# A change to a kernel

A Trainium2 kernel in raw Bass. Each change is traced through the code before it is run; then its result is given, and at the end why.

## The inputs

From the reference program:

~~~python
kernel_name = 'mk_metaformer_d1_conv_nchw256_r2_0886f8'
~~~

The reference program's inputs, by name, type and shape:

~~~text
x: float32 [16, 128, 32, 32]
L0_conv_w_qkv: float32 [768, 128]
L0_conv_w_out: float32 [128, 256]
L0_conv_b_out: float32 [128]
L0_ffn_Wr: float32 [128, 8]
L0_ffn_br: float32 [8]
L0_ffn_W1: float32 [8, 128, 128]
L0_ffn_b1: float32 [8, 128]
L0_ffn_g1: float32 [8, 128]
L0_ffn_be1: float32 [8, 128]
L0_ffn_m1: float32 [8, 128]
L0_ffn_v1: float32 [8, 128]
L0_ffn_W2: float32 [8, 128, 128]
L0_ffn_b2: float32 [8, 128]
L0_ffn_g2: float32 [8, 128]
L0_ffn_be2: float32 [8, 128]
L0_ffn_m2: float32 [8, 128]
L0_ffn_v2: float32 [8, 128]
L0_ffn_Wo: float32 [8, 128, 128]
L0_ffn_bo: float32 [8, 128]
~~~

## The kernel

This version passes the check below. Parts that the changes do not touch are left out, as marked.

~~~python
from contextlib import ExitStack
import numpy as np
import concourse.bass as bass
from concourse import mybir
F32 = mybir.dt.float32
F32R = mybir.dt.float32r
ALU = mybir.AluOpType
ACT = mybir.ActivationFunctionType
AX = mybir.AxisListType
IMAGES, C, SIDE = 16, 128, 32
PIXELS = SIDE * SIDE
CHUNKS = PIXELS // 128
# ... lines 13 to 20 left out
CONSTANTS = {MINUS_HALF: -0.5, BN_EPS_K: BN_EPS, ONE_C: 1.0 / C, MINUS_ONE: -1.0}
TWO_MEAN, DIFFERENCE, SQUARES, BETWEEN, MINUS_MEAN, WITHIN, VARIANCE = range(7)
SHIFT, RSTD = range(2)
OF_X, OF_X1 = slice(0, 1), slice(1, 2)
def wait(engine, semaphore, count):
    if not isinstance(count, int) or count > 0:
        engine.wait_ge(semaphore, count)
def at(t, n):
    return isinstance(t, int) and t == n
def metaformer_kernel(nc, x, w_qkv, w_out, b_out, Wr, br, W1, W2, Wo, small, bo, ident_in, heads_in, out):
# ... lines 31 to 36 left out
    LAST_PIECES = [slice(0, BANK), slice(BANK, BANK + 256), slice(BANK + 256, PIXELS)]
    MIDDLE = 6
    CONSTANTS_SET = 8 + len(CONSTANTS)
    x1_dram = nc.dram_tensor("x1_scratch", [IMAGES, C, PIXELS], F32, kind="Internal").ap()
    rows_dram = nc.dram_tensor("rows_scratch", [IMAGES + 4, 1, 3 * PIXELS], F32, kind="Internal").ap()
    route_dram = nc.dram_tensor("route_scratch", [EXPERTS, PIXELS], F32, kind="Internal").ap()
    with ExitStack() as ctx:
# ... lines 44 to 56 left out
        bo_sb = sb("bo_sb", [EXPERTS, C])
        bo_full = sb("bo_full", [EXPERTS, C])
        wr_sb = sb("wr_sb", [C, EXPERTS])
        br_sb = sb("br_sb", [128, EXPERTS])
        feat = sb("feat", [128, CHUNKS, C])
# ... lines 62 to 65 left out
        wqkv_sb = sb("wqkv_sb", [128, 6, C])
        wout_sb = sb("wout_sb", [C, LATENT])
        bout_sb = sb("bout_sb", [C, 1])
        wkT_hi = sb("wkT_hi", [C, LATENT], F32R)
        wkT_lo = sb("wkT_lo", [C, LATENT], F32R)
# ... lines 71 to 76 left out
        xT = sb("xT", [128, CHUNKS, C])
        x1T = sb("x1T", [128, CHUNKS, C])
# ... lines 79 to 82 left out
        x_res = [sb(f"x_res{p}", [C, PIXELS]) for p in range(2)]
        sb("spacer", [128, 56])
        xn_hi = [sb(f"xn_hi{p}", [C, PIXELS], F32R) for p in range(2)]
        xn_lo = [sb(f"xn_lo{p}", [C, PIXELS], F32R) for p in range(2)]
# ... lines 87 to 92 left out
        gT = sb("gT", [C, LATENT])
        y_sb = sb("y_sb", [128, 2, C])
        mT_hi = sb("mT_hi", [C, C], F32R)
        mT_lo = sb("mT_lo", [C, C], F32R)
        xn2T = sb("xn2T", [128, CHUNKS, C])
# ... lines 98 to 100 left out
        st = sb("st", [128, 2, CHUNKS, 6])
        terms = sb("terms", [128, 7, 2, CHUNKS])
        norms = sb("norms", [128, 4, 2, 2, CHUNKS])
        p_tok, p_chan, p_k, p_e, p_g = banks(0, 2), banks(2, 2), banks(4, 2), banks(6, 1), banks(7, 1)
        k_out = [p_k, p_tok]
        p_late = banks(6, 2)
# ... lines 107 to 110 left out
        r0_spread, r_loaded, x_scaled = sem("r0_spread"), sem("r_loaded"), sem("x_scaled")
# ... lines 112 to 114 left out
        in_loaded = [sem(f"in_loaded{r}") for r in range(4)]
# ... lines 116 to 122 left out
        mean_done, wk_centred, w_centred, wout_spread = sem("mean_done"), sem("wk_centred"), sem("w_centred"), sem("wout_spread")
# ... lines 124 to 126 left out
        k_done, tx_done, y_done = sem("k_done"), sem("tx_done"), sem("y_done")
# ... lines 128 to 131 left out
        copy1_done, copy2_done = sem("copy1_done"), sem("copy2_done")
        g_moved, max_done, negmax_done = sem("g_moved"), sem("max_done"), sem("negmax_done")
        rsum_done, y_moved, stats1_done, m_lo_done = sem("rsum_done"), sem("y_moved"), sem("stats1_done"), sem("m_lo_done")
        x1_done, xn_lo_done, stats2_done, norm2_first = sem("x1_done"), sem("xn_lo_done"), sem("stats2_done"), sem("norm2_first")
        stats_done = [stats1_done, stats2_done]
        sums_done, terms_done, var_done = sem("sums_done"), sem("terms_done"), sem("var_done")
        rstd_done, ln_done = sem("rstd_done"), sem("ln_done")
        norm2_middle = sem("norm2_middle")
        norm2_last, feat_done = sem("norm2_last"), sem("feat_done")
        def rounds(engine, step):
            def valid(t):
                return dict(s=t + 3 < IMAGES, n=t + 2 < IMAGES, a=t + 1 < IMAGES, c=t >= 1, f=t >= 2, d=t >= 3)
            for t in range(4):
                step(t, t, **valid(t))
            with engine.Fori(0, 2) as i:
                for t in range(4, 8):
# ... lines 148 to 154 stand in the diff
            return 4 * u - 4 * r + 16
        def stored_count(index, q):
            return 8 * index - 8 * q + 16
        featT = xT[:].rearrange("p n c -> p (n c)")
        logits = sb("logits", [128, CHUNKS, EXPERTS])
        top = sb("top", [128, CHUNKS])
        shifted = sb("shifted", [128, CHUNKS, EXPERTS])
        grown = sb("grown", [128, CHUNKS, EXPERTS])
        total = sb("total", [128, CHUNKS])
        share = sb("share", [128, CHUNKS])
        route = sb("route", [128, EXPERTS, CHUNKS])
        routeT = sb("routeT", [EXPERTS, PIXELS])
        route_rows = heads[0:EXPERTS * CHUNKS, :]
        bias_out = x1T[:].rearrange("p n c -> p (n c)")
        sb("spacer_experts", [128, 104])
        xs_in = [sb(f"xs_in{p}", [C, PIXELS]) for p in range(2)]
        xs_hi = [sb(f"xs_hi{p}", [C, PIXELS], F32R) for p in range(2)]
        xs_lo = [sb(f"xs_lo{p}", [C, PIXELS], F32R) for p in range(2)]
# ... lines 173 to 176 left out
        feat_most = sb("feat_most", [C, PIXELS])
# ... lines 178 to 180 left out
        x_in = [route_all[:, 6], route_all[:, 7], z2_early[0], z2_early[1]]
        x_tokens = [xT[:], as_tokens(4), xs_in[1][:].rearrange("p (n c) -> p n c", c=C), as_tokens(5)]
        x1_tokens = [x1T[:], w_raw[:, 2]]
        def rstd_rows(t):
            return xs_in[0][:] if isinstance(t, int) and t < 4 else w_raw[:, 0].rearrange("p e h -> p (e h)")
# ... lines 186 to 215 left out
        def exists(s):
            return not isinstance(s, int) or 0 <= s < SLOTS
        block = ctx.enter_context(nc.Block())
        @block.sync
        def _(sp):
            sp.dma_start(ident[:], ident_in).then_inc(ident_loaded, 16)
            sp.dma_start(x_in[0][:, 0:BANK], x[0][:, 0:BANK]).then_inc(x0_loaded, 16)
            sp.dma_start(x_in[0][:, BANK:PIXELS], x[0][:, BANK:PIXELS]).then_inc(in_loaded[0], 16)
# ... lines 224 to 228 left out
            sp.dma_start(x_in[1], x[1]).then_inc(in_loaded[1], 16)
# ... lines 230 to 234 left out
            for u in (2, 3):
                sp.dma_start(x_in[u], x[u]).then_inc(in_loaded[u], 16)
            def load_rows(b):
                sp.wait_ge(xs_made, b)
                sp.dma_start(rows[:].rearrange("p (k c) -> p k c", k=2),
                             rows_dram[b + 4].rearrange("o (k c) -> o k c", k=3)[:, 0:3:2, :].to_broadcast([128, 2, PIXELS])
                             ).then_inc(rows_loaded, 16)
            def store_rows(index, q):
                sp.wait_ge(rows_moved, index + 1)
                sp.dma_start(rows_dram[index].rearrange("o (r c) -> (o r) c", c=128), rows_out[q][:]).then_inc(rows_stored[q], 16)
            def step(t, r, s, n, a, c, f, d):
                p = r % 2
                q = 1 - p
                store_rows(t, p)
                if a:
                    sp.wait_ge(rows_stored[p], stored_count(t, p))
                    wait(sp, x_scaled, t)
                    if at(t, 0):
                        sp.wait_ge(by_head_done, 2)
# ... lines 254 to 265 stand in the diff
                    load_rows(0)
                    sp.dma_start(xs_in[0][:], x1_dram[0]).then_inc(xs_loaded[0], 16)
                if at(t, IMAGES - 1):
                    sp.wait_ge(rows_stored[1], stored_count(5, 1))
                    sp.wait_ge(x1_stored[1], 16)
                    sp.wait_ge(g_done, IMAGES - 1)
                    sp.dma_start(xs_in[1][:], x1_dram[1]).then_inc(xs_loaded[1], 16)
                if not isinstance(t, int) or t >= 2:
                    sp.wait_ge(x1t_done, t - 1)
                sp.dma_start(x_res[p][:], x[t]).then_inc(res_loaded[p], 16)
                if c:
                    sp.wait_ge(x1_done, t)
                    sp.dma_start(x1_dram[t - 1], x_res[q][:]).then_inc(x1_stored[q], 16)
                if at(t, IMAGES - 2):
                    load_rows(1)
            rounds(sp, step)
# ... lines 282 to 306 left out
            with sp.Fori(0, IMAGES // 2 - 1) as i:
                for p in range(2):
                    load(2 * i + (2 + p), p)
            sp.wait_ge(out_done, IMAGES - 1)
            sp.dma_start(out[IMAGES - 2], x_res[0][:]).then_inc(out_stored[0], 16)
            sp.wait_ge(out_stored[0], 16 * (IMAGES // 2))
            for n, px in enumerate(LAST_PIECES):
                sp.wait_ge(last_done, n + 1)
                sp.dma_start(out[IMAGES - 1][:, px], x_res[1][:, px]).then_inc(out_stored[n % 2], 16)
            sp.wait_ge(out_stored[0], 16 * (IMAGES // 2 + 2))
            sp.wait_ge(out_stored[1], 16 * (IMAGES // 2))
        @block.tensor
        def _(pe):
            def step(t, r, s, n, a, c, f, d):
                p = r % 2
                q = 1 - p
# ... lines 323 to 330 stand in the diff
                    pe.wait_ge(by_head_moved, 1)
                    turn_rows(-1, 3, p_e)
                    turn_x(2, 2, 1)
                if at(t, 1):
                    pe.wait_ge(w1_shifted, 1)
                    pe.wait_ge(cols_done, 1)
                    spread_scales(p_chan, S2)
                if c:
                    pe.wait_ge(g_moved, t)
                    heads_out()
                if f:
                    pe.wait_ge(x1_done, t - 1)
                    turn(p_chan, lambda n: x_res[p][:, 128 * n:128 * (n + 1)]).then_inc(x1t_done, 1)
                if s and not at(t, 0):
                    turn_x(t + 3, (r + 3) % 4, 2 * t + 1)
                if at(t, IMAGES - 1):
                    pe.wait_ge(exp_done, 2 * t + 1)
                    pe.wait_ge(xs_lo_done, 1)
                    half_layer1(p_k, 0, 0)
                if c:
                    pe.wait_ge(y_moved, t)
# ... lines 352 to 356 left out
                if at(t, IMAGES - 1):
                    half_layer1(p_k, 0, 1).then_inc(l1_done, 1)
                if c:
                    pe.wait_ge(m_lo_done, t)
                    wait(pe, copy2_done, t - 1)
# ... lines 362 to 374 left out
            def turn_x(u, k, exponentials):
                pe.wait_ge(in_loaded[k], in_count(u, k))
                pe.wait_ge(exp_done, exponentials)
                pe.wait_ge(copy1_done, u)
                turn(p_k, lambda n: x_in[k][:, 128 * n:128 * (n + 1)]).then_inc(tx_done, 1)
            def product_by_head(j):
                pe.wait_ge(w_centred, 1)
                pe.wait_ge(wout_spread, j + 1)
                pe.matmul((p_e, p_g)[j], wqkv_sb[:, 4 + j, :], wout_by_head[:, j].rearrange("p h c -> p (h c)"),
                          start=True, stop=True).then_inc(by_head_done, 1)
# ... lines 385 to 391 left out
            def add_m(q):
                for n in range(2):
                    px = slice(BANK * n, BANK * (n + 1))
# ... lines 395 to 398 left out
            def turn_rows(t, k, bank):
                pe.wait_ge(ln_done, t + 3)
                wait(pe, rows_moved, t + 1)
# ... lines 402 to 405 left out
            def keep_running(count):
                for _ in range(count):
                    pe.matmul(p_late[:, 0:128], minus_mean[:], minus_mean[:], start=True, stop=True)
# ... lines 409 to 418 left out
                mm.then_inc(shift_done, 1)
            def shifts_through_wo():
                pe.wait_ge(t2_ready, 1)
                pe.wait_ge(by_head_moved, 2)
                for e in range(EXPERTS):
                    mm = pe.matmul(p_g[0:EXPERTS, 256:384], t2_diag[:].rearrange("p e f -> p (e f)")[:, 8 * e:8 * (e + 1)],
                                   w_raw[:, 2, e, :], start=e == 0, stop=e == EXPERTS - 1)
                mm.then_inc(wo_t2_done, 1)
            def turn(dst, chunk):
                return turn_part(dst, 128, chunk)
            def turn_part(dst, rows, chunk, first=0, last=CHUNKS):
                for n in range(first, last):
                    mm = pe.transpose(dst[0:rows, 128 * n:128 * (n + 1)], chunk(n), ident[:])
                return mm
            def k_half(t, p, j):
                half = slice(128 * j, 128 * (j + 1))
# ... lines 435 to 441 stand in the diff
                        pe.wait_ge(copy1_done, min(t + 3, IMAGES) if isinstance(t, int) else t + 3)
                for n in range(2):
                    px = slice(BANK * n, BANK * (n + 1))
                    if at(t, 0) and (j, n) == (0, 1):
                        pe.wait_ge(xn_lo_done, 1)
                    for w, xs in ((wkT_hi, xn_hi), (wkT_lo, xn_hi), (wkT_hi, xn_lo)):
                        mm = pe.matmul(k_out[j][:, px], w[:, half], xs[p][:, px],
                                       start=w is wkT_hi and xs is xn_hi, stop=xs is xn_lo)
                    mm.then_inc(k_done, 1)
            def turn_e(t, i):
                if i == 0:
                    pe.wait_ge(exp_done, 2 * t + 2)
                    pe.wait_ge(rows_moved, t + 1)
                if i == 3:
                    pe.wait_ge(e_moved, 4 * t + 1)
                for n in range(2):
# ... lines 458 to 462 left out
            def add_g(t, r, i):
# ... lines 464 to 466 left out
                for n in range(2):
                    chunk = 2 * i + n
                    mm = pe.matmul(p_g[:, 0:LATENT], x_tokens[r][:, chunk, :], ekT[:, chunk, :],
# ... lines 470 to 472 left out
            def layer(dst, which, e, hi, lo, first, last):
                for w, part in ((w_hi, hi), (w_lo, hi), (w_hi, lo)):
                    for n in range(2):
                        px = slice(BANK * n, BANK * (n + 1))
# ... lines 477 to 479 left out
            def half_layer1(dst, s, n):
                px = slice(BANK * n, BANK * (n + 1))
# ... lines 482 to 485 left out
            def half_layer2(n):
                px = slice(BANK * n, BANK * (n + 1))
# ... lines 488 to 493 left out
            def layer1(s, k, image):
# ... lines 495 to 497 left out
                wait(pe, h1_lo_done, s - 1)
                layer(z1[k % 2], 0, e, xs_hi[p], xs_lo[p], True, True).then_inc(l1_done, 1)
            def layer2(s, k):
                pe.wait_ge(h1_lo_done, s + 1)
                if isinstance(s, int) and s <= EARLY:
                    wait(pe, z2_moved, s)
# ... lines 504 to 509 left out
            def layer3(s, k, image):
# ... lines 511 to 513 left out
                if isinstance(s, int) and s == L3_LAG:
# ... lines 515 to 517 left out
                if isinstance(s, int) and s == SLOTS - 1 + L3_LAG:
                    for n in range(2):
                        px = slice(BANK * n, BANK * (n + 1))
# ... lines 521 to 525 left out
                else:
                    layer(y, 2, e, h2_hi[r], h2_lo[r], e == 0, e == EXPERTS - 1).then_inc(l3_done, 1)
            pe.wait_ge(const_set, 1)
            keep_running(6)
            pe.wait_ge(ident_loaded, 16)
            pe.wait_ge(x0_loaded, 16)
            turn_part(p_k, 128, lambda n: x_in[0][:, 128 * n:128 * (n + 1)], 0, 4).then_inc(x0_turned, 1)
            pe.wait_ge(in_loaded[0], 16)
            turn_part(p_k, 128, lambda n: x_in[0][:, 128 * n:128 * (n + 1)], 4, CHUNKS).then_inc(tx_done, 1)
            keep_running(5)
            pe.wait_ge(attn_w, 4 * 16)
            for j in range(2):
                mm = pe.transpose(p_chan[:, BANK + 128 * j:BANK + 128 * (j + 1)],
                                  wout_sb[:, 128 * j:128 * (j + 1)], ident[:])
            mm.then_inc(wT_done, 1)
            pe.wait_ge(wk_centred, 1)
# ... lines 542 to 555 stand in the diff
            pe.wait_ge(g_moved, IMAGES)
            heads_out()
            pe.wait_ge(x1_done, IMAGES - 1)
            half_layer1(p_k, 1, 0)
            half_layer1(p_k, 1, 1).then_inc(l1_done, 1)
            pe.wait_ge(y_moved, IMAGES)
            turn_rows(IMAGES, 0, p_g)
            for j in range(2):
                mm = pe.matmul(p_g[:, 256:384], wqkv_sb[:, j, :], y_sb[:, j, :], start=j == 0, stop=j == 1)
            mm.then_inc(m_done, 1)
            pe.wait_ge(copy2_done, IMAGES - 1)
            half_layer2(0)
            pe.wait_ge(m_lo_done, IMAGES)
            add_m(1)
            half_layer2(1).then_inc(l2_done, 1)
            pe.wait_ge(x1_done, IMAGES)
            turn(p_late, lambda n: x_res[1][:, 128 * n:128 * (n + 1)]).then_inc(x1t_done, 1)
# ... lines 573 to 576 left out
            layer1_into(p_k, 2)
            pe.wait_ge(feat_done, IMAGES - 1)
            turn(p_chan, lambda n: feat[:, n, :]).then_inc(turned, 1)
            pe.wait_ge(rows_moved, IMAGES + 3)
            layer1_into(p_late, 3)
            layer2(2, 2)
            pe.wait_ge(feat_most_moved, 1)
            pe.wait_ge(norm2_first, IMAGES - SHARED)
            pe.wait_ge(norm2_middle, 1)
            pe.wait_ge(norm2_last, IMAGES)
            turn(p_chan, lambda n: xn2T[:, n, :]).then_inc(last_turned, 1)
            pe.wait_ge(h1_lo_done, 3)
            layer1_into(p_k, 4)
            pe.wait_ge(h1_lo_done, 4)
            pe.wait_ge(feat_moved, 1)
            for n in range(CHUNKS):
                mm = pe.matmul(p_late[:, EXPERTS * n:EXPERTS * (n + 1)], featT[:, 128 * n:128 * (n + 1)], wr_sb[:], start=True, stop=True)
# ... lines 594 to 599 left out
            turn(p_late, lambda n: route[:, 0, n:n + 1].to_broadcast([128, 128])).then_inc(spread, 1)
            pe.wait_ge(h1_lo_done, 5)
            turn(p_k, lambda n: route[:, 1, n:n + 1].to_broadcast([128, 128])).then_inc(spread, 1)
            pe.wait_ge(z2_moved, EARLY)
            turn(p_tok, lambda n: route[:, 2, n:n + 1].to_broadcast([128, 128])).then_inc(spread, 1)
# ... lines 605 to 611 left out
            layer1_into(p_late, 5)
# ... lines 613 to 627 left out
        def _(act):
            def expert_weights_high(k):
                nc.scalar.copy(w_hi[:, k].rearrange("p e h -> p (e h)"),
                               w_raw[:, k].rearrange("p e h -> p (e h)")).then_inc(w_hi_done, 1)
            def step(t, r, s, n, a, c, f, d):
                p = r % 2
                q = 1 - p
                if c:
                    act.wait_ge(g_done, t)
                    wait(act, y_done, t - 1)
                    nc.scalar.copy(gT[:], p_g[:, 0:LATENT]).then_inc(g_moved, 1)
# ... lines 639 to 643 left out
                if at(t, 0):
                    move_by_head(1)
                    copy_x(2, 2)
                if f:
                    act.wait_ge(x1t_done, t - 1)
                    wait(act, norm2_last, t - 3)
                    if at(t, 3):
                        act.wait_ge(w_split, 1)
                    nc.scalar.copy(x1_tokens[p], p_chan.rearrange("p (n c) -> p n c", c=C)).then_inc(copy2_done, 1)
                if c:
                    act.wait_ge(m_done, t)
                    wait(act, mx_done, t - 1)
                    nc.scalar.copy(mT_hi[:], p_g[:, 256:384]).then_inc(m_hi_done, 1)
                move_e(t, r, 0)
                move_e(t, r, 1)
                if s and not at(t, 0):
                    copy_x(t + 3, (r + 3) % 4)
                if at(t, IMAGES - 2):
                    first_xs_high(0)
                if at(t, IMAGES - 1):
                    h1_high(0, 0, p_k)
                    norm2_high(t - 3, q)
                if a and not at(t, 0):
                    high_part(t, (r + 1) % 4, q)
# ... lines 668 to 675 stand in the diff
                    act.wait_ge(w1_shifted, 1)
                    expert_weights_high(0)
# ... lines 678 to 688 stand in the diff
                nc.scalar.copy(xn_hi[q][:], x_in[k]).then_inc(xn_hi_done, 1)
            def norm2_high(image, q):
                act.wait_ge(ln_done, image + 6)
                act.wait_ge(feat_done, image)
                k = (image + 3) % 4
                for n in range(norm2_split(image)):
                    ins = nc.scalar.activation(xn2T[:, n, :], x1_tokens[q][:, n, :], ACT.Identity,
                                               bias=norms[:, k, SHIFT, 1, n:n + 1], scale=norms[:, k, RSTD, 1, n:n + 1])
                ins.then_inc(norm2_first, 1)
            def move_by_head(j):
                act.wait_ge(by_head_done, j + 1)
                nc.scalar.copy(by_head[:, j], (p_e, p_g)[j]).then_inc(by_head_moved, 1)
            def spread_wout(j):
                act.wait_ge(wT_done, 1)
                for h in range(4):
                    ins = nc.scalar.activation(wout_by_head[:, j, h], p_chan[:, BANK + 128 * j:BANK + 128 * (j + 1)], ACT.Identity,
                                               scale=heads[:, HEAD_DIM * h:HEAD_DIM * h + 1])
                ins.then_inc(wout_spread, 1)
            def move_rows(index, q, bank):
                act.wait_ge(rows_turned, index + 1)
                if not isinstance(index, int) or index >= 2:
# ... lines 710 to 712 left out
            def first_xs_high(b):
                act.wait_ge(xs_made, b + 1)
                nc.scalar.copy(xs_hi[b][:], xs_in[b][:]).then_inc(xs_hi_done, 1)
            def move_e(t, r, i):
                act.wait_ge(e_done, 4 * t + i + 1)
                if i == 0:
                    act.wait_ge(ln_done, t + 1)
                    wait(act, g_done, t)
# ... lines 721 to 725 left out
            def exp_half(t, p, j):
                act.wait_ge(negmax_done, 2 * t + j + 1)
                if j == 0:
                    wait(act, e_done, 4 * t)
                if j == 0:
                    wait(act, rsum_done, t - 1)
                nc.scalar.activation(ek[j], k_out[j], ACT.Exp, bias=negmax[:, j:j + 1],
                                     accum_out=sums[p][:, j:j + 1]).then_inc(exp_done, 1)
            def h1_high(s, k, src=None):
                r = k % 2
                act.wait_ge(l1_done, s + 1)
                wait(act, l2_done, s - 1)
                nc.scalar.activation(h1_hi[r][:], z1[r] if src is None else src, ACT.Relu).then_inc(h1_hi_done, 1)
            def z2_out(s):
                act.wait_ge(l2_done, s + 1)
                nc.scalar.copy(z2_early[s], z2).then_inc(z2_moved, 1)
            def keep_spread(e, src):
                act.wait_ge(spread, e + 1)
                if e < 2:
                    act.wait_ge(h2w_done, e + 1)
                nc.scalar.copy(route_all[:, e, :], src).then_inc(spread_moved[e], 1)
            def h2_high(s, k):
                r = k % RING
                act.wait_ge(h2w_done, s + 2 if at(s, EARLY - 1) else s + 1)
                wait(act, l3_done, s - RING + 1)
                nc.scalar.copy(h2_hi[r][:], h2w[r]).then_inc(h2_hi_done, 1)
            act.wait_ge(x0_turned, 1)
            nc.scalar.copy(x_tokens[0][:, 0:4, :], p_k[:, 0:BANK].rearrange("p (n c) -> p n c", c=C)).then_inc(x0_copied, 1)
            act.wait_ge(tx_done, 1)
            nc.scalar.copy(x_tokens[0][:, 4:CHUNKS, :], p_k[:, BANK:PIXELS].rearrange("p (n c) -> p n c", c=C)).then_inc(copy1_done, 1)
# ... lines 756 to 766 stand in the diff
            act.wait_ge(g_done, IMAGES)
            act.wait_ge(y_done, IMAGES - 1)
            nc.scalar.copy(gT[:], p_g[:, 0:LATENT]).then_inc(g_moved, 1)
            move_rows(IMAGES, 0, p_e)
            act.wait_ge(x1t_done, IMAGES - 1)
            act.wait_ge(norm2_first, IMAGES - 3 - SHARED)
            act.wait_ge(norm2_last, IMAGES - 3)
            nc.scalar.copy(x1T[:], p_tok).then_inc(copy2_done, 1)
            act.wait_ge(m_done, IMAGES)
            move_rows(IMAGES + 1, 1, p_g)
            act.wait_ge(mx_done, IMAGES - 1)
            nc.scalar.copy(mT_hi[:], p_g[:, 256:384]).then_inc(m_hi_done, 1)
            h1_high(1, 1, p_k)
            z2_out(0)
            act.wait_ge(x1t_done, IMAGES)
            nc.scalar.copy(xT[:], p_late).then_inc(copy2_done, 1)
# ... lines 783 to 801 left out
            nc.scalar.copy(route_rows, p_chan[0:EXPERTS * CHUNKS, 0:128]).then_inc(routeT_moved, 1)
# ... lines 803 to 805 left out
            keep_spread(0, p_late)
            h2_high(1, 1)
            keep_spread(1, p_k)
            act.wait_ge(bias_done, 1)
            nc.scalar.copy(bias_out, y).then_inc(bias_moved, 1)
# ... lines 811 to 814 left out
            def slot(s, k, image):
# ... lines 816 to 819 left out
                if k % EXPERTS == 4 and exists(s + EXPERTS):
                    p = 1 - k // EXPERTS
                    act.wait_ge(xs_made, image + 2)
                    wait(act, l1_done, s - 4)
                    nc.scalar.copy(xs_hi[p][:], xs_in[p][:]).then_inc(xs_hi_done, 1)
            slots(act, slot)
        @block.vector
        def _(dve):
            flat = [w_raw[:, k].rearrange("p e h -> p (e h)") for k in range(3)]
            def step(t, r, s, n, a, c, f, d):
                p = r % 2
                q = 1 - p
                for j in range(2):
                    head_max(t, j)
                if c:
                    dve.wait_ge(exp_done, 2 * t)
                    nc.vector.reciprocal(rsum[:], sums[q][:]).then_inc(rsum_done, 1)
                    dve.wait_ge(rsum_done, t)
                    dve.wait_ge(y_done, t)
                    wait(dve, m_done, t - 1)
                    for j in range(2):
# ... lines 841 to 852 stand in the diff
                    dve.wait_ge(shift_done, 1)
                    dve.wait_ge(scaled, 1)
                    nc.vector.tensor_tensor(flat[0], flat[0], p_chan, ALU.add).then_inc(w1_shifted, 1)
# ... lines 856 to 861 stand in the diff
                    dve.wait_ge(mx_done, t)
                    dve.wait_ge(res_loaded[q], 8 * t + (0 if q else 8))
                    nc.vector.scalar_tensor_tensor(out=x_res[q][:], in0=p_chan, scalar=bout_sb[:, 0:1], in1=x_res[q][:],
                                                   op0=ALU.add, op1=ALU.add).then_inc(x1_done, 1)
                if a:
                    dve.wait_ge(xn_hi_done, t + 2)
# ... lines 868 to 873 stand in the diff
                    norm2_part(IMAGES - 3, x1_tokens[1])
            def scale_first(half):
                px = slice(BANK * half, BANK * (half + 1))
                dve.wait_ge(r0_spread, half + 1)
                nc.vector.tensor_tensor(x_in[0][:, px], x_in[0][:, px], p_tok[:, px], ALU.mult).then_inc(x0_scaled, 1)
            def centre(k, n, order):
                nc.vector.tensor_reduce(w_mean[:, k:k + n], wqkv_sb[:, k:k + n, :], AX.X, ALU.add).then_inc(mean_done, 1)
                dve.wait_ge(mean_done, 2 * order + 1)
                nc.vector.tensor_scalar(w_mean[:, k:k + n], w_mean[:, k:k + n], 1.0 / C, None, ALU.mult).then_inc(mean_done, 1)
                dve.wait_ge(mean_done, 2 * order + 2)
                return nc.vector.tensor_tensor(wqkv_sb[:, k:k + n, :], wqkv_sb[:, k:k + n, :],
                                               w_mean[:, k:k + n].unsqueeze(2).to_broadcast([128, n, C]), ALU.subtract)
            def scale_weights(k):
                dve.wait_ge(expert_w, 6 * 16)
                dve.wait_ge(bcast_done, k + 1)
                nc.vector.tensor_tensor(flat[k], flat[k], p_chan, ALU.mult).then_inc(scaled, 1)
            def halves(k, tokens, image):
                halves_part(k, tokens, image, 0, CHUNKS).then_inc(stats_done[k], 1)
            def halves_part(k, tokens, image, first, last):
                dve.wait_ge((copy1_done, copy2_done)[k], image + 1)
# ... lines 894 to 904 left out
            def statistics(t, ks):
                h, o = st[:, ks], terms[:, :, ks]
                if ks.start == 0:
                    dve.wait_ge(stats_done[0], t + 3)
                if ks.stop == 2:
                    dve.wait_ge(stats_done[1], t - 2)
                wait(dve, ln_done, t + 2)
                nc.vector.tensor_tensor(o[:, TWO_MEAN], h[:, :, :, 1], h[:, :, :, 4], ALU.add)
                nc.vector.tensor_tensor(o[:, DIFFERENCE], h[:, :, :, 1], h[:, :, :, 4], ALU.subtract)
                nc.vector.tensor_tensor(o[:, SQUARES], h[:, :, :, 2], h[:, :, :, 5], ALU.add).then_inc(sums_done, 1)
                dve.wait_ge(sums_done, t + 3)
                nc.vector.scalar_tensor_tensor(out=o[:, BETWEEN], in0=o[:, DIFFERENCE], scalar=0.25, in1=o[:, DIFFERENCE],
                                               op0=ALU.mult, op1=ALU.mult)
                nc.vector.tensor_scalar(o[:, MINUS_MEAN], o[:, TWO_MEAN], -0.5, None, ALU.mult)
                nc.vector.scalar_tensor_tensor(out=o[:, WITHIN], in0=o[:, SQUARES], scalar=1.0 / C, in1=eps[:, ks],
                                               op0=ALU.mult, op1=ALU.add).then_inc(terms_done, 1)
                dve.wait_ge(terms_done, t + 3)
                nc.vector.tensor_tensor(o[:, VARIANCE], o[:, WITHIN], o[:, BETWEEN], ALU.add).then_inc(var_done, 1)
            def head_max(t, j):
# ... lines 924 to 927 left out
                wait(dve, exp_done, 2 * t + j - 1)
                nc.vector.tensor_scalar(negmax[:, j:j + 1], rawmax[:, j, 0:1], rawmax[:, j, 1:2], -1.0,
                                        ALU.max, ALU.mult).then_inc(negmax_done, 1)
            def h1_low(s, k, src=None):
                r = k % 2
                dve.wait_ge(h1_hi_done, s + 1)
                nc.vector.scalar_tensor_tensor(out=h1_lo[r][:], in0=z1[r] if src is None else src, scalar=0.0, in1=h1_hi[r][:].bitcast(F32),
                                               op0=ALU.max, op1=ALU.subtract).then_inc(h1_lo_done, 1)
            def weigh(s, k):
                e = k % EXPERTS
                z, weights = z2, route_all[:, e, :]
                if isinstance(s, int) and s < EARLY:
# ... lines 940 to 945 left out
                if at(s, 0) or at(s, 1):
                    dve.wait_ge(spread, s + 1)
                    weights = (p_late, p_k)[s]
                elif isinstance(s, int) and s < EXPERTS:
                    dve.wait_ge(*((spread_moved[s], 1) if s < SPREAD else (route_loaded[s], 16)))
                wait(dve, h2_hi_done, s - RING + 1)
                wait(dve, h2_lo_done, s - RING + 1)
# ... lines 953 to 960 left out
            for n in range(4):
                nc.vector.bn_stats(st[:, 0, n, :], x_tokens[0][:, n, :])
            dve.wait_ge(copy1_done, 1)
            for n in range(4, CHUNKS):
                ins = nc.vector.bn_stats(st[:, 0, n, :], x_tokens[0][:, n, :])
            ins.then_inc(stats_done[0], 1)
            statistics(-2, OF_X)
            dve.wait_ge(attn_w, 4 * 16)
            centre(2, 2, 0).then_inc(wk_centred, 1)
            dve.wait_ge(wk_hi_done, 1)
            nc.vector.tensor_tensor(wkT_lo[:], p_chan[:, 0:LATENT], wkT_hi[:].bitcast(F32), ALU.subtract).then_inc(wk_moved, 1)
            centre(4, 2, 1).then_inc(w_centred, 1)
            scale_first(0)
            scale_first(1)
            dve.wait_ge(xn0_hi_done, 1)
            nc.vector.tensor_tensor(xn_lo[0][:, 0:BANK], x_in[0][:, 0:BANK], xn_hi[0][:, 0:BANK].bitcast(F32),
                                    ALU.subtract).then_inc(xn0_lo_done, 1)
            dve.wait_ge(xn_hi_done, 1)
            nc.vector.tensor_tensor(xn_lo[0][:, BANK:PIXELS], x_in[0][:, BANK:PIXELS], xn_hi[0][:, BANK:PIXELS].bitcast(F32),
# ... lines 980 to 986 stand in the diff
            dve.wait_ge(rsum_done, IMAGES)
            dve.wait_ge(y_done, IMAGES)
            dve.wait_ge(m_done, IMAGES - 1)
            for j in range(2):
                ins = nc.vector.tensor_scalar(y_sb[:, j, :], p_g[:, 128 * j:128 * (j + 1)], rsum[:, j:j + 1], None, ALU.mult)
            ins.then_inc(y_moved, 1)
            halves_part(1, x1T, IMAGES - 2, 0, CHUNKS).then_inc(stats_done[1], 1)
            dve.wait_ge(m_hi_done, IMAGES)
            nc.vector.tensor_tensor(mT_lo[:], p_g[:, 256:384], mT_hi[:].bitcast(F32), ALU.subtract).then_inc(m_lo_done, 1)
            statistics(IMAGES + 1, OF_X1)
            dve.wait_ge(mx_done, IMAGES)
            dve.wait_ge(res_loaded[1], 8 * IMAGES)
            nc.vector.scalar_tensor_tensor(out=x_res[1][:], in0=p_chan, scalar=bout_sb[:, 0:1], in1=x_res[1][:],
                                           op0=ALU.add, op1=ALU.add).then_inc(x1_done, 1)
            h1_low(1, 1, p_k)
            norm2_part(IMAGES - 2, x1T)
            halves(1, xT, IMAGES - 1)
            statistics(IMAGES + 2, OF_X1)
# ... lines 1005 to 1012 left out
            nc.vector.tensor_tensor(logits[:], p_late[:, 0:CHUNKS * EXPERTS].rearrange("p (n e) -> p n e", e=EXPERTS),
# ... lines 1014 to 1043 left out
            for n in range(2):
                px = slice(BANK * n, BANK * (n + 1))
# ... lines 1046 to 1052 left out
        def _(pool):
# ... lines 1054 to 1089 left out
            def statistics(t, k, ks):
                pool.wait_ge(var_done, t + 3)
                wait(pool, rows_turned, t - 2)
                wait(pool, e_moved, min(4 * t - 4, 4 * IMAGES) if isinstance(t, int) else 4 * t - 4)
                ins = nc.gpsimd.tensor_tensor(norms[:, k, RSTD, ks], terms[:, VARIANCE, ks],
                                              const[:, MINUS_HALF].rearrange("p (k n) -> p k n", k=2)[:, ks], ALU.pow)
                if ks.stop == 1:
                    ins.then_inc(ln_done, 1)
                else:
                    ins.then_inc(rstd_done, 1)
                    pool.wait_ge(rstd_done, t - 2)
                    nc.gpsimd.tensor_tensor(norms[:, k, SHIFT, 1], terms[:, MINUS_MEAN, 1], norms[:, k, RSTD, 1],
                                            ALU.mult).then_inc(ln_done, 1)
            def norm2(image, k, src, chunks):
                pool.wait_ge(ln_done, image + 6)
                wait(pool, feat_done, image)
                nc.gpsimd.tensor_tensor(ln_wait[:], const[:, ONE_C, 0:CHUNKS], const[:, ONE_C, 0:CHUNKS], ALU.add)
                for n in chunks:
                    ins = nc.gpsimd.tensor_scalar(xn2T[:, n, :], src[:, n, :], norms[:, k, RSTD, 1, n:n + 1],
                                                  norms[:, k, SHIFT, 1, n:n + 1], ALU.mult, ALU.add)
                ins.then_inc(norm2_last, 1)
            def scale_x(t, k):
                pool.wait_ge(r_loaded, 16 * t + 16)
                pool.wait_ge(tx_done, t + 2)
                nc.gpsimd.tensor_tensor(x_in[k], x_in[k], rstd_rows(t), ALU.mult).then_inc(x_scaled, 1)
            def scale_xs(b, p):
                pool.wait_ge(xs_loaded[p], 8 * b + (8 if p else 16))
                pool.wait_ge(rows_loaded, 16 * b + 16)
                nc.gpsimd.tensor_tensor(xs_in[p][:], xs_in[p][:], rows[:, PIXELS:], ALU.mult).then_inc(xs_scaled, 1)
            def shift_xs(b, p):
                pool.wait_ge(xs_scaled, b + 1)
                nc.gpsimd.tensor_tensor(xs_in[p][:], xs_in[p][:], rows[:, 0:PIXELS], ALU.add).then_inc(xs_made, 1)
            def low_part(k, count):
                pool.wait_ge(w_hi_done, count)
                nc.gpsimd.tensor_tensor(w_lo[:, k].rearrange("p e h -> p (e h)"), w_raw[:, k].rearrange("p e h -> p (e h)"),
                                        w_hi[:, k].rearrange("p e h -> p (e h)").bitcast(F32), ALU.subtract).then_inc(w_split, 1)
            def split_low(b, p):
                pool.wait_ge(xs_hi_done, b + 1)
                nc.gpsimd.tensor_tensor(xs_lo[p][:], xs_in[p][:], xs_hi[p][:].bitcast(F32), ALU.subtract).then_inc(xs_lo_done, 1)
            def h2_low(s, k):
                r = k % RING
                pool.wait_ge(h2_hi_done, s + 1)
                nc.gpsimd.tensor_tensor(h2_lo[r][:], h2w[r], h2_hi[r][:].bitcast(F32), ALU.subtract).then_inc(h2_lo_done, 1)
            def step(t, r, s, n, a, c, f, d):
# ... lines 1134 to 1156 stand in the diff
            def add_feature(image):
                if norm2_split(image):
                    pool.wait_ge(norm2_first, image + 1 - SHARED)
                pool.wait_ge(norm2_last, image + 1)
                wait(pool, feat_done, image)
                nc.gpsimd.tensor_tensor(feat[:], feat[:], xn2T[:], ALU.add).then_inc(feat_done, 1)
            statistics(-2, 2, OF_X)
            second_layer()
            statistics(-1, 3, OF_X)
            rounds(pool, step)
            def bias_x1(b, p):
                pool.wait_ge(x1_loaded[p], 8 * b + (8 if p else 16))
                nc.gpsimd.tensor_tensor(x_res[p][:], x_res[p][:], bias_out, ALU.add).then_inc(x1_biased, 1)
            add_feature(IMAGES - 3)
            scale_xs(1, 1)
            for image, tokens in ((IMAGES - 2, x1T), (IMAGES - 1, xT)):
                statistics(image + 3, (image + 3) % 4, OF_X1)
# ... lines 1174 to 1176 left out
            shift_xs(1, 1)
            pool.wait_ge(route_done, 1)
            split_low(1, 1)
# ... lines 1180 to 1184 left out
            def slot(s, k, image):
                if exists(s - 2) and not at(s, SLOTS + 1):
                    h2_low(s - 2, k - 2)
                if k % EXPERTS == 1 and exists(s + EXPERTS):
                    scale_xs(image + 1, 1 - k // EXPERTS)
                if k % EXPERTS == 3 and exists(s + EXPERTS):
                    shift_xs(image + 1, 1 - k // EXPERTS)
                if k % EXPERTS == 5 and exists(s + EXPERTS):
                    split_low(image + 1, 1 - k // EXPERTS)
# ... lines 1194 to 1198 left out
def kernel(x, L0_conv_w_qkv, L0_conv_w_out, L0_conv_b_out, L0_ffn_Wr, L0_ffn_br, L0_ffn_W1, L0_ffn_b1, L0_ffn_g1,
# ... lines 1200 to 1206 left out
    arrays = {
        "x": np.asarray(x).reshape(IMAGES, C, PIXELS),
        "w_qkv": np.asarray(L0_conv_w_qkv),
        "w_out": np.asarray(L0_conv_w_out),
        "b_out": np.asarray(L0_conv_b_out).reshape(C, 1),
# ... lines 1212 to 1224 left out
    out = nc.dram_tensor("out_0", [IMAGES, C, PIXELS], F32, kind="ExternalOutput").ap()
    metaformer_kernel(nc, *args, out)
    result = run(nc, [arrays], core_ids=[0]).results[0]["out_0"]
    return result.reshape(IMAGES, C, SIDE, SIDE)
~~~

## The check

Each version is built for the chip and then run in the instruction-level simulator with its race detector on. The run must end, and the outputs must be finite and agree with the reference within bounds. A version can fail by a data race, a semaphore race, a deadlock, NaN or inf, wrong values, a read of memory that it has not written, or a refusal by the build. The simulator fills memory that was never written with NaN and refuses most reads of bytes that still belong to an earlier tile.

## Change 1, to the kernel above

~~~diff
--- before.py
+++ after.py
@@ -148,7 +148,7 @@
                     step(4 * i + t, t % 4, **valid(t))
             for t in range(IMAGES - 4, IMAGES):
                 step(t, t % 4, **valid(t))
-        SHARED = IMAGES - 5
+        SHARED = IMAGES - 7
         def norm2_split(image):
             return 4 if isinstance(image, int) and image >= SHARED else 0
         def in_count(u, r):
@@ -254,12 +254,13 @@
                     if not isinstance(t, int):
                         sp.wait_ge(w_split, 2)
                     sp.dma_start(rstd_rows(t), rows_dram[t, 0:1, PIXELS:2 * PIXELS].to_broadcast([128, PIXELS])).then_inc(r_loaded, 16)
+                    sp.wait_ge(r_loaded, 16 * t + 16)
                 if not isinstance(t, int) or t >= 2:
                     sp.wait_ge(x1_stored[p], 8 * t - 8 * p)
                 if not isinstance(t, int) or t + 4 < IMAGES:
                     sp.wait_ge(xn_lo_done, t + 1)
                     sp.dma_start(x_in[r], x[t + 4]).then_inc(in_loaded[r], 16)
-                if at(t, IMAGES - 3):
+                if at(t, IMAGES - 4):
                     sp.wait_ge(rows_stored[0], stored_count(4, 0))
                     sp.wait_ge(x1_stored[0], 16)
                     sp.wait_ge(by_head_done, 2)
@@ -323,8 +324,9 @@
                 k_half(t, p, 0)
                 k_half(t, p, 1)
                 if at(t, 0):
+                    pe.wait_ge(copy1_done, 2)
+                    product_by_head(0)
                     product_by_head(1)
-                    pe.wait_ge(wout_spread, 2)
                     pe.wait_ge(wk_moved, 1)
                     pe.wait_ge(first_cols_done, 1)
                     spread_scales(p_chan, S1)
@@ -435,7 +437,7 @@
                 if j == 0:
                     if at(t, 0):
                         pe.wait_ge(xn0_lo_done, 1)
-                        pe.wait_ge(copy1_done, 2)
+                        pe.wait_ge(copy1_done, 1)
                         pe.wait_ge(wk_moved, 1)
                     else:
                         pe.wait_ge(xn_lo_done, t + 1)
@@ -542,14 +544,12 @@
             for k in range(2):
                 mm = pe.transpose(p_chan[:, 128 * k:128 * (k + 1)], wqkv_sb[:, 2 + k, :], ident[:])
             mm.then_inc(wkT_done, 1)
-            pe.wait_ge(in_loaded[1], 16)
-            pe.wait_ge(copy1_done, 1)
-            turn(p_k, lambda n: x_in[1][:, 128 * n:128 * (n + 1)]).then_inc(tx_done, 1)
             pe.wait_ge(ln_done, 1)
             for first in (0, 4):
                 turn_part(p_tok, 128, lambda n: norms[:, 2, RSTD, 0, n:n + 1].to_broadcast([128, 128]),
                           first, first + 4).then_inc(r0_spread, 1)
-            product_by_head(0)
+            pe.wait_ge(in_loaded[1], 16)
+            turn(p_late, lambda n: x_in[1][:, 128 * n:128 * (n + 1)]).then_inc(tx_done, 1)
             rounds(pe, step)
             pe.wait_ge(h1_lo_done, 1)
             turn(p_tok, lambda n: x_res[0][:, 128 * n:128 * (n + 1)]).then_inc(x1t_done, 1)
@@ -668,8 +668,8 @@
                 move_e(t, r, 2)
                 move_e(t, r, 3)
                 if at(t, 0):
+                    high_part(t, (r + 1) % 4, q)
                     copy_x(3, 3)
-                    high_part(t, (r + 1) % 4, q)
                     act.wait_ge(expert_w, 6 * 16)
                     expert_weights_high(2)
                 if at(t, 1):
@@ -678,11 +678,11 @@
                 if at(t, 2):
                     act.wait_ge(scaled, 2)
                     expert_weights_high(1)
-                if at(t, IMAGES - 2):
+                if isinstance(t, int) and SHARED <= t - 3 < IMAGES - 4:
                     norm2_high(t - 3, q)
-            def copy_x(u, k):
+            def copy_x(u, k, src=p_k):
                 act.wait_ge(tx_done, u + 1)
-                nc.scalar.copy(x_tokens[k], p_k.rearrange("p (n c) -> p n c", c=C)).then_inc(copy1_done, 1)
+                nc.scalar.copy(x_tokens[k], src.rearrange("p (n c) -> p n c", c=C)).then_inc(copy1_done, 1)
             def high_part(t, k, q):
                 act.wait_ge(x_scaled, t + 1)
                 wait(act, mx_done, t)
@@ -756,11 +756,11 @@
             spread_wout(0)
             act.wait_ge(wkT_done, 1)
             nc.scalar.copy(wkT_hi[:], p_chan[:, 0:LATENT]).then_inc(wk_hi_done, 1)
-            copy_x(1, 1)
             act.wait_ge(x0_scaled, 1)
             nc.scalar.copy(xn_hi[0][:, 0:BANK], x_in[0][:, 0:BANK]).then_inc(xn0_hi_done, 1)
             act.wait_ge(x0_scaled, 2)
             nc.scalar.copy(xn_hi[0][:, BANK:PIXELS], x_in[0][:, BANK:PIXELS]).then_inc(xn_hi_done, 1)
+            copy_x(1, 1, p_late)
             spread_wout(1)
             move_by_head(0)
             rounds(act, step)
@@ -841,12 +841,13 @@
                         ins = nc.vector.tensor_scalar(y_sb[:, j, :], p_g[:, 128 * j:128 * (j + 1)], rsum[:, j:j + 1], None, ALU.mult)
                     ins.then_inc(y_moved, 1)
                 if at(t, 0):
+                    centre(0, 2, 2)
                     scale_weights(0)
                     halves(0, x_tokens[2], 2)
                 if at(t, 1):
                     scale_weights(1)
-                if n or d:
-                    statistics(t, slice(0 if n else 1, 2 if d else 1))
+                if n:
+                    statistics(t, slice(0, 2 if d else 1))
                 if at(t, 0):
                     dve.wait_ge(wo_t2_done, 1)
                     nc.vector.tensor_tensor(bo_full[:], p_g[0:EXPERTS, 256:384], bo_sb[:], ALU.add).then_inc(bo_full_done, 1)
@@ -856,6 +857,8 @@
                 if c:
                     dve.wait_ge(m_hi_done, t)
                     nc.vector.tensor_tensor(mT_lo[:], p_g[:, 256:384], mT_hi[:].bitcast(F32), ALU.subtract).then_inc(m_lo_done, 1)
+                if at(t, IMAGES - 1):
+                    statistics(t, OF_X1)
                 if f:
                     halves(1, x1_tokens[p], t - 2)
                 if c:
@@ -868,6 +871,8 @@
                     nc.vector.tensor_tensor(xn_lo[q][:], x_in[(r + 1) % 4], xn_hi[q][:].bitcast(F32), ALU.subtract).then_inc(xn_lo_done, 1)
                 if s:
                     halves(0, x_tokens[(r + 3) % 4], t + 3)
+                if at(t, IMAGES - 2):
+                    statistics(t, OF_X1)
                 if at(t, IMAGES - 1):
                     h1_low(0, 0, p_k)
                     statistics(IMAGES, OF_X1)
@@ -980,7 +985,6 @@
                                     ALU.subtract).then_inc(xn_lo_done, 1)
             halves(0, x_tokens[1], 1)
             statistics(-1, OF_X)
-            centre(0, 2, 2)
             rounds(dve, step)
             dve.wait_ge(exp_done, 2 * IMAGES)
             nc.vector.reciprocal(rsum[:], sums[1][:]).then_inc(rsum_done, 1)
@@ -1134,23 +1138,25 @@
                 q = 1 - r % 2
                 if at(t, IMAGES - 2):
                     shift_xs(0, 0)
-                if a:
-                    scale_x(t, (r + 1) % 4)
-                if n or d:
-                    statistics(t, r, slice(0 if n else 1, 2 if d else 1))
-                if at(t, IMAGES - 2):
-                    split_low(0, 0)
                 if at(t, 1):
                     low_part(2, 1)
                 if at(t, 2):
                     low_part(0, 2)
                 if at(t, 3):
                     low_part(1, 3)
+                if n:
+                    pool.wait_ge(var_done, t + 3)
+                if a:
+                    scale_x(t, (r + 1) % 4)
+                if at(t, IMAGES - 2):
+                    split_low(0, 0)
+                if n or d:
+                    statistics(t, r, slice(0 if n else 1, 2 if d else 1))
+                if at(t, IMAGES - 3):
+                    scale_xs(0, 0)
                 if d:
                     norm2(t - 3, r, x1_tokens[q], range(norm2_split(t - 3), CHUNKS))
                     add_feature(t - 3)
-                if at(t, IMAGES - 3):
-                    scale_xs(0, 0)
                 if at(t, IMAGES - 1):
                     statistics(IMAGES, 0, OF_X1)
                     norm2(IMAGES - 3, 0, x1_tokens[1], range(norm2_split(IMAGES - 3), CHUNKS))
~~~

### Trace

1. The hunks, in order.
   - `SHARED` goes 11 → 9, which feeds `norm2_split`, `norm2_first` counts and xn2T chunks 0–3.
   - SP gets a wait on `r_loaded`, and the block that loads rows and xs_in[0] moves from t=13 to t=12.
   - PE moves `product_by_head(0)` into step 0 (p_e). The k_half wait on `copy1_done` goes 2 → 1. Image 1 is turned into p_late instead of p_k.
   - ACT swaps `high_part` and `copy_x(3,3)` at t=0, calls `norm2_high` at t=12..14, and gives `copy_x` a source. Image 1's copy moves later.
   - DVE moves `centre(0,2,2)` into step 0. `statistics` for t=14 and t=15 moves to new places (st, terms, `var_done`).
   - Pool moves `low_part`, adds a wait on `var_done`, and puts `scale_x` before `split_low` and `statistics`. `scale_xs(0,0)` now precedes `norm2`.

2. Do the `SHARED` counts add up? The ACT condition `SHARED <= t - 3 < IMAGES - 4` gives images 9, 10, 11 at t=12, 13, 14, and t=15 gives image 12. The tail wait is `IMAGES - 3 - SHARED` = 4, which matches these four. `add_feature(9)` waits for 1 and `add_feature(10)` for 2, as produced. Steps 4–11 use a symbolic t, so `norm2_split` is 0 there, and their last image is 8. PE's final count is 7, for images 9..15; the call for image 15 lies in left-out lines. Pool writes chunks 4–7 and ACT writes 0–3, which are disjoint, and both wait for `feat_done` to reach image.

3. Could `add_feature(9)` block? It needs ACT's call at the end of step 12, which waits for `ln_done` 15. Pool's `statistics(12)` precedes the wait in Pool's program. ACT's earlier `high_part(12)` needs `x_scaled` 13, which is also issued earlier on Pool. No cycle appears.

4. SP's added wait on `r_loaded` 16t+16 is on a DMA it has just issued, so it finishes. For the earlier load, `stored_count(4, 0)` is 48, the stores of indices 0, 2 and 4, all issued by t=12. xs_in[0] last served `rstd_rows` for t < 4; SP's `wait(sp, x_scaled, t)` at t=12 proves those reads over. What `rows` aliases is left out, so nothing is concluded there.

5. Does p_late hold anything live when image 1 is turned? `keep_running` wrote it earlier on PE, and the skill's TensorE page says matmuls complete in program order. ACT reads p_late in `copy_x(1, 1, p_late)`. `product_by_head(0)` then writes p_e (bank 6) after `pe.wait_ge(copy1_done, 2)`, so the read has ended. `product_by_head(1)` writes p_g after the same wait.

6. The weaker `copy1_done` 1 in k_half(0) protects p_k, which now holds only image 0. ACT's second copy supplies count 1, and the first copy precedes it on ACT. For p_tok, `xn0_lo_done` is signalled after both `scale_first` calls on DVE, so their reads of p_tok are past. The removed `pe.wait_ge(wout_spread, 2)` is replaced by the wait for `j + 1` = 2 inside `product_by_head(1)`, ahead of `spread_scales(p_chan, S1)`.

7. Is there a cycle at start-up? ACT's `move_by_head(0)` waits for PE's step 0 product. That product needs the k_half inputs xn_hi, which ACT wrote before, and xn_lo, which DVE wrote, plus `copy1_done` 2 and `wout_spread` 1, also earlier on ACT. DVE's `halves(0, x_tokens[1], 1)` needs only `copy1_done` 2. It proceeds.

8. Step 0 on Pool: `scale_x(0)` now waits for `var_done` 3. DVE's `statistics(0)` needs `halves(0, x_tokens[2], 2)`, hence `copy1_done` 3, from ACT's `copy_x(2, 2)`. That is ahead of `high_part(0)`, so ACT is not waiting on itself. `copy_x(3, 3)` later feeds DVE only after xn_lo. PE's place for turning image 3 is left out.

9. `low_part(2,1)` at t=1 needs `w_hi_done` 1 from ACT's step 0; t=2 needs 2 from step 1; t=3 needs 3 from step 2. Each producer's `high_part` uses a `scale_x` of an earlier Pool step. The moved `centre(0,2,2)` still precedes the first `y_moved` (t=1) on DVE, ahead of PE's use of wqkv_sb 0 and 1; its `mean_done` waits, 5 and 6, match its third place.

10. Which image does `statistics(t, OF_X1)` belong to? It waits for `stats_done[1]` at t-2, meaning images 0..t-3. Pool follows with `norm2(t - 3, r, ...)` using norms slot r. So `statistics(14)` must read image 11's entries of st[:, 1].

11. st is `[128, 2, CHUNKS, 6]`: one slot for X1, none per image. `halves` for X1 fills it; the body is left out, but the printed `nc.vector.bn_stats(st[:, 0, n, :], ...)` and `h = st[:, ks]` show the layout. In a middle step, t=8, DVE runs `statistics(8)` for image 5 and only then `halves(1, x1_tokens[p], 6)`.

12. Step 14 by hand. n is false (16 < 16), so the first call is skipped. f is true, so `halves(1, x1_tokens[0], 12)` runs and `stats_done[1]` becomes 13. Then x1_done and xn_lo follow; s is false. Only then does `if at(t, IMAGES - 2): statistics(t, OF_X1)` run. Its wait for 12 is already met, yet st[:, 1] now describes image 12.

13. Is another copy of image 11's statistics kept? At t=13, `statistics(13)` handled image 10, and `halves(1, ..., 11)` followed. No statistics call runs between that and step 14's `halves`. Image 11's values are overwritten unread. At t=15 the call comes before `halves(1, ..., 13)` and correctly uses image 12. The end-of-step `statistics(IMAGES)` follows `halves` for image 13 and wants image 13, also correct.

14. Consequence: norms slot 2 gets image 12's mean and rstd for image 11. `norm2` and `norm2_high` for image 11 use it, so feat and possibly the routing shift. Rows index 15 (= 11 + 4) carries it into `rows_dram`, and `shift_xs`/`scale_xs` normalise image 11's expert input with another image's per-token statistics. Over 128 channels, token variances differ by several percent and means by about a tenth of a deviation. The numbers are finite.

15. Could step 14 hang? DVE's late call needs `ln_done` 16, from Pool's step 13. Pool's step 14 does `scale_x(14)` before waiting for `var_done` 17, so xn_lo is reachable; ACT's `norm2_high(11)` waits for `ln_done` 17 only after `high_part(14)`. It runs through.

16. Weighing: the overwritten st[:, 1] is certain on every schedule, sits on one in-order engine, and is met by satisfied waits, so no race or hang should be reported from it. The remaining doubt is the unseen aliasing of `rows` and whether one image's error exceeds the bound. The forecast is finite, wrong values, chiefly in image 11.

Verdict before the run: it gives wrong values (chance of passing: 6 in 100).

### Result

The version failed with a data race.

~~~text
RaceCondition: Single-core race (core 0)
READ(st) without proper synchronization with prior op WRITE(st) which is DVE instruction #528, but this READ is only synchronized with DVE instructions through #527.
Prior Instruction I-4647 : DVE BNStats wait:S[copy2_done]>=13 out=[dt.float32@st_set+48:[[96, 128], [1, 6]]] in=[dt.float32@x1T_set:[[1024, 128], [1, 128]]] 
Current Instruction I-4662 : DVE TensorTensor wait:S[ln_done]>=16 out=[dt.float32@terms_set+8:[[112, 128], [1, 8]]] in=[dt.float32@st_set+49:[[96, 128], [6, 8]], dt.float32@st_set+52:[[96, 128], [6, 8]]] op=AluOpType.add 
~~~

## Trying a fix

Step 12 of the trace found this. I-4662, waiting for `ln_done` 16, is the late `statistics(t, OF_X1)` of t=14. I-4647, waiting for `copy2_done` 13, is a `bn_stats` of image 12. The call must precede `halves(1, ...)`, where the t=15 call already stands.

~~~diff
--- before.py
+++ after.py
@@ -858,5 +858,5 @@
                     dve.wait_ge(m_hi_done, t)
                     nc.vector.tensor_tensor(mT_lo[:], p_g[:, 256:384], mT_hi[:].bitcast(F32), ALU.subtract).then_inc(m_lo_done, 1)
-                if at(t, IMAGES - 1):
+                if at(t, IMAGES - 2) or at(t, IMAGES - 1):
                     statistics(t, OF_X1)
                 if f:
@@ -872,6 +872,4 @@
                 if s:
                     halves(0, x_tokens[(r + 3) % 4], t + 3)
-                if at(t, IMAGES - 2):
-                    statistics(t, OF_X1)
                 if at(t, IMAGES - 1):
                     h1_low(0, 0, p_k)
~~~

At t=14 `statistics` now reads image 11's entries, covered by `stats_done[1]` 12, and its own `sums_done` wait ends those reads before `halves` for image 12. Counts do not change. `ln_done` 16 comes from Pool's step 13, so no new cycle appears. What remains is a second fault in step 15 or the left-out tail, for instance a PE wait that needs `statistics(15)` early; that seems less likely than a pass. Chance of passing: 82 in 100.

The patched version passed the check.

The pass bears out the cause: with the t=14 call beside the t=15 one, ahead of `halves(1, ...)`, no race is left and the values agree. The patch cures the fault, since image 11's statistics are read before they are replaced. It gives up only the late place of `statistics(14)`, after `xn_lo`. The other hunks passed together and were not tested singly; the patched version was not run on a chip.

## Why change 1 failed

A same-engine read after write on VectorE needs a wait or an explicit drain: as the Trainium skill's VectorE page states, the per-op DRAIN does not make it safe; issue order is not completion. Before the change, `if n or d:` stood ahead of `halves`, so a count of t-2 covered the newest entries. Raising it to 13 at the late place would only quiet the report. A chip would give image 11 the wrong statistics anyway; stale reads are less likely, as two DVE instructions intervene.

The trace in hindsight. Step 16 went wrong: the overwritten st[:, 1] "sits on one in-order engine, and is met by satisfied waits, so no race or hang should be reported from it". It took issue order for completion. Step 12 had already written down the evidence: `stats_done[1]` becomes 13 while the late call waits for 12. A wait met by an older increment leaves the newer writes unordered. The `sums_done` and `terms_done` waits between DVE instructions in `statistics` show the kernel guarding such reads. Steps 11 to 14 found the right lines and the real loss of image 11's values, but the race is reported first. The patched version cures both with one move.

To carry over. When a reader moves past the next writer of a single-slot buffer on the same VectorE queue, compare its wait count with that writer's increment: a lower count leaves the read after write unordered unless another wait or an explicit drain covers that write. Where the reader wants the earlier contents, it also gets the wrong generation of data, which no wait cures.
